# A change to a kernel

A Trainium2 kernel in raw Bass. Each change is traced through the code before it is run; then its result is given, and at the end why.

## The inputs

The reference program's inputs, by name, type and shape:

~~~text
L0_attn_a_x: float32 [1, 2048, 128]
L0_attn_a_Wq: float32 [128, 128]
L0_attn_a_bq: float32 [128]
L0_attn_a_Wk: float32 [128, 128]
L0_attn_a_bk: float32 [128]
L0_attn_a_Wv: float32 [128, 128]
L0_attn_a_bv: float32 [128]
L0_attn_a_Wp: float32 [128, 128]
L0_attn_a_bp: float32 [128]
L0_attn_b_W_qkv: float32 [128, 384]
L0_attn_b_b_qkv: float32 [384]
L0_attn_b_W_out: float32 [128, 128]
L0_attn_b_b_out: float32 [128]
L0_ffn_W_r: float32 [128, 128]
L0_ffn_W_k: float32 [128, 128]
L0_ffn_W_v: float32 [128, 128]
L0_ffn_mu_r: float32 [128]
L0_ffn_mu_k: float32 [128]
~~~

## The kernel

This version passes the check below. Parts that the changes do not touch are left out, as marked.

~~~python
from contextlib import ExitStack
import numpy as np
import concourse.bass as bass
from concourse import mybir
F32 = mybir.dt.float32
BF16 = mybir.dt.bfloat16
ALU = mybir.AluOpType
ACT = mybir.ActivationFunctionType
AX_X = mybir.AxisListType.X
P = 128
S = 2048
H, HD = 16, 8
TILES = S // P
CHUNK = 512
CHUNKS = S // CHUNK
TPC = CHUNK // P
HG = 4
GROUPS = H // HG
UNITS = GROUPS * CHUNKS
STEPS = TILES
ROWS = HG * TPC
# ... lines 22 to 27 stand in the diff
ITEMS = HG * STEPS + 2
TOTAL_ITEMS = UNITS * ITEMS
TURN_STEP = 3
RING = 4
VW = HD + 1
STRIP = 32
PARTS_Q = (0, 0, 1, 0, 2, 1)
PARTS_K = (0, 1, 0, 2, 0, 1)
MROW = 64
SCALE = float(1.0 / np.sqrt(HD))
EPS = 1e-5
ROPE_BASE = 10000.0
(BQ, BK, BQ_SWAP, BK_SWAP, MU_R, MU_K, BV, BP, B_OUT, B_QKV) = range(10)
N_COLS = 6
N_ROWS = 12
def build(nc, x_in, wq, bq, wk, bk, wv, bv, wp, bp, w_qkv, b_qkv, w_out, b_out,
          w_r, w_k, w_v, mu_r, mu_k, cos_t, sin_t, zero_rows, out):
    with ExitStack() as ctx:
        def sb(name, shape, dt):
            return ctx.enter_context(nc.sbuf_tensor(name, shape, dt))
        def sem(name):
            return ctx.enter_context(nc.semaphore(name))
        psum = ctx.enter_context(nc.psum_tensor("psum", [P, 8, CHUNK], F32))
        x = sb("x", [P, TILES, P], F32)
        xnT = sb("xnT", [P, 1 + S], F32)
        attn = sb("attn", [P, TILES, P], F32)
        xn = attn
        kst = sb("kst", [P, 2 * HG * S], BF16)
        qst = sb("qst", [P, 2, HG, CHUNKS, CHUNK], BF16)
        qflat = qst[:].rearrange("p a j c t -> p (a j c t)")
        probs = sb("probs", [P, RING, HG * CHUNK], F32)
        v_all = sb("v_all", [P, GROUPS * TILES * HG * VW], F32)
        v_unit = sb("v_unit", [P, TILES, HG, STRIP], F32)
        o_unit = sb("o_unit", [P, CHUNK], F32)
        parts = [sb("k_parts", [P, 3, S], BF16), sb("q_parts", [P, 3, S], BF16)]
        def in_probs(slot, half):
            return probs[:, slot, half * 2 * CHUNK:(half + 1) * 2 * CHUNK].rearrange("p (b t) -> p b t", b=2)
        cos = probs[:, 0, :]
        sin = probs[:, 1, :]
        comb = in_probs(2, 0)
# ... lines 68 to 74 stand in the diff
        act2 = in_probs(2, 0)
        qkv = kst[:].bitcast(F32)[:, 0:TILES * 3 * P].rearrange("p (n e) -> p n e", n=TILES)
        prod = probs
        hs = qflat.bitcast(F32)[:, 0:TILES * H * H].rearrange("p (n e) -> p n e", n=TILES)
        he = qflat.bitcast(F32)[:, TILES * H * H:2 * TILES * H * H].rearrange("p (n e) -> p n e", n=TILES)
        ctx_raw = parts[0][:].rearrange("p s t -> p (s t)").bitcast(F32)[:, 0:TPC * P].rearrange(
# ... lines 81 to 83 left out
        hrden = sb("hrden", [P, TPC * H], F32)
        wa = sb("wa", [P, 4, P], F32)
        wsw = sb("wsw", [P, 2, P], F32)
        wqkv = sb("wqkv", [P, 3 * P], F32)
# ... lines 88 to 93 stand in the diff
        bcast = sb("bcast", [P, 3, P], F32)
        ident = sb("ident", [P, P], F32)
        ident_b = sb("ident_b", [P, P], BF16)
        ones_row = sb("ones_row", [1, P], F32)
# ... lines 98 to 101 left out
        stats = sb("stats", [P, TILES, 6], F32)
        mv = sb("mv", [P, TILES, 2], F32)
        veps = sb("veps", [P, TILES], F32)
        std = sb("std", [P, TILES], F32)
        rstd = sb("rstd", [P, TILES], F32)
        mpart = sb("mpart", [P, ROWS * KC], F32)
        nmax = sb("nmax", [P, ROWS], F32)
        nmax_r = sb("nmax_r", [P, 2, ROWS], F32)
        nmax_p = sb("nmax_p", [P, ROWS, 3], BF16)
        o_tok = sb("o_tok", [P, TPC * HG, VW], F32)
# ... lines 112 to 124 stand in the diff
        weights_done = sem("weights_done")
        vectors_done = sem("vectors_done")
        dve_step = sem("dve_step")
        var_ready = sem("var_ready")
# ... lines 129 to 131 left out
        turned_copied = sem("turned_copied")
        proj_ready = sem("proj_ready")
        comb_ready = sem("comb_ready")
        hi_ready = sem("hi_ready")
        resid_ready = sem("resid_ready")
        mid_ready = sem("mid_ready")
        lo_ready = sem("lo_ready")
# ... lines 139 to 141 left out
        stack_loading = sem("stack_loading")
        stacks_ready = sem("stacks_ready")
# ... lines 144 to 162 left out
        ctx_ready = sem("ctx_ready")
        xb_ready = sem("xb_ready")
        op_ready = sem("op_ready")
        bias_step = sem("bias_step")
# ... lines 167 to 172 stand in the diff
        act_ready = sem("act_ready")
        kv_ready = sem("kv_ready")
        stored = sem("stored")
        MSTEPS = 6
        def turn_bank(c):
            return psum[:, c % 2, :]
        def proj_bank(n):
            return psum[:, 2 + n % 2, :]
# ... lines 181 to 205 left out
        def max_item(unit, half):
            if isinstance(unit, int) and unit == 0:
                return half
            return unit * ITEMS + (2 + HG * MAX_STEPS[half] + HG - 1 + half - ITEMS)
        def slot(unit, t, j):
            return item(0 if has_next_unit(unit) else UNITS - 1, t, j) % SLOTS
        def sm_banks(kc):
            return psum[:, SLOTS + 2 * kc:SLOTS + 2 + 2 * kc, :].rearrange("p b t -> p (b t)")
        acc = psum[:, 7, :]
        def max_rows(bank):
            return psum[MROW:MROW + 3, bank, :].bitcast(BF16)
        def max_slot(unit, half):
            first = isinstance(unit, int) and unit == 0
            return (half if first else item(0, MAX_STEPS[half], HG - 1) - 1) % SLOTS
        def turned_slot(last):
            return ((TOTAL_ITEMS if last else item(0, TURN_STEP, HG - 1)) + 1) % SLOTS
        def k_cols(unit, j, first, n):
# ... lines 223 to 230 stand in the diff
                body(unit, True, True, True)
            body(UNITS - 2, True, False, True)
            body(UNITS - 1, False, False, True)
        block = ctx.enter_context(nc.Block())
        @block.sync
# ... lines 236 to 242 stand in the diff
            sp.dma_start(wout[:], w_out).then_inc(w_loaded, 16)
            for i, w in enumerate((w_r, w_k, w_v)):
                sp.dma_start(wf_in[:, i, :], w).then_inc(w_loaded, 16)
            sp.dma_start(cos, cos_t).then_inc(trig_loaded, 16)
            sp.dma_start(sin, sin_t).then_inc(trig_loaded, 16)
            for n in range(2 * CHUNKS):
                c, kq = n // 2, n % 2
                sp.wait_ge(lo_ready, n + 1)
                cs = slice(c * CHUNK, (c + 1) * CHUNK)
# ... lines 252 to 275 stand in the diff
                sp.dma_start(dst, x[:, c * TPC:(c + 1) * TPC, :]).then_inc(stored, 16)
            sp.wait_ge(stored, 16 * CHUNKS)
        @block.gpsimd
        def _(pool):
            def row(slot, src):
                pool.dma_start(rows[0:1, slot, :], src).then_inc(rows_loaded, 16)
            for slot, v in ((BQ, bq), (BK, bk), (BV, bv), (BP, bp), (B_OUT, b_out), (MU_R, mu_r), (MU_K, mu_k)):
                row(slot, v.rearrange("(a d) -> a d", a=1))
            pool.dma_start(rows[0:1, B_QKV:N_ROWS, :].rearrange("p k d -> p (k d)"),
                           b_qkv.rearrange("(a d) -> a d", a=1)).then_inc(rows_loaded, 16)
            pool.memset(ident[:], 0.0).then_inc(pool_step, 1)
            pool.memset(ones_row[:], 1.0).then_inc(pool_step, 1)
            pool.wait_ge(pool_step, 2)
            pool.affine_select(out=ident[:], in_=ident[:], compare_op=ALU.not_equal, fill=1.0, base=0,
# ... lines 290 to 306 stand in the diff
                    pool.tensor_copy(
                        v_unit[:, first:first + n, :, 0:VW],
                        v_all[:, bass.ds((unit // CHUNKS) * (TILES * HG * VW) + first * HG * VW, n * HG * VW)
                              ].rearrange("p (t j e) -> p t j e", t=n, j=HG)).then_inc(v_unit_ready, 1)
# ... lines 311 to 314 left out
            pool.tensor_tensor(bias_left[:, 0, :], b_row, bias_row[:, 0, :], ALU.subtract).then_inc(bias_step, 1)
# ... lines 316 to 318 left out
            pool.tensor_tensor(bias_left[:, 1, :], bias_left[:, 0, :], bias_row[:, 1, :],
                               ALU.subtract).then_inc(bias_step, 1)
# ... lines 321 to 325 left out
            pool.tensor_tensor(x[:], x[:], bcast[:, 2, :].unsqueeze(1).to_broadcast([P, TILES, P]),
                               ALU.add).then_inc(xb_ready, 1)
        @block.scalar
        def _(act):
            act.sem_inc(ring_taken, SLOTS)
            def weights():
                act.wait_ge(w_loaded, 9 * 16)
                for i in range(2):
                    pair = wa[:, i, :].rearrange("p (n two) -> p n two", two=2)
                    swap = wsw[:, i, :].rearrange("p (n two) -> p n two", two=2)
                    act.copy(swap[:, :, 0], pair[:, :, 1])
# ... lines 337 to 345 stand in the diff
                act.wait_ge(turned, n + 1)
                act.copy(xnT[:, 1 + c * CHUNK:1 + (c + 1) * CHUNK], turn_bank(c)).then_inc(turned_copied, 1)
            def split():
                for n in range(2 * CHUNKS + 1):
                    if n < 2 * CHUNKS:
                        c, kq = n // 2, n % 2
                        act.wait_ge(comb_ready, n + 1)
                        act.copy(parts[kq][:, 0, c * CHUNK:(c + 1) * CHUNK], comb[:, n % 2, :]).then_inc(hi_ready, 1)
                    if n >= 1:
                        c, kq = (n - 1) // 2, (n - 1) % 2
                        act.wait_ge(resid_ready, n)
                        act.copy(parts[kq][:, 1, c * CHUNK:(c + 1) * CHUNK],
                                 resid[:, (n - 1) % 2, :]).then_inc(mid_ready, 1)
            def copy_max(unit, half):
                act.wait_ge(ring_ready, max_item(unit, half) + 1)
                act.copy(qst[MROW:MROW + 3, bass.ds((unit // CHUNKS) % 2, 1), 2 * half:2 * half + 2,
                             bass.ds(unit % CHUNKS, 1), :],
                         max_rows(max_slot(unit, half)).rearrange("p (a j c t) -> p a j c t", a=1, j=2, c=1)
                         ).then_inc(ring_taken, 1)
            def copy_acc(unit):
                act.wait_ge(pv_done, unit * STEPS + (STEPS + RING))
# ... lines 367 to 372 left out
            def unit_body(unit, has_next, has_second, has_before):
                for t in range(STEPS):
                    for j in range(HG):
# ... lines 376 to 380 left out
                        if j == 0:
                            act.wait_ge(pv_done, unit * STEPS + (t + 1))
                        act.activation(probs[:, t % RING, j * CHUNK:(j + 1) * CHUNK], psum[:, slot(unit, t, j), :],
                                       ACT.Exp, scale=SCALE).then_inc(ring_taken, 1)
# ... lines 385 to 389 left out
            def ffn(f):
                for c in range(CHUNKS):
                    n = CHUNKS * f + c
                    act.wait_ge(rk_ready, n + 1)
                    if c >= 2:
                        act.wait_ge(x_new, CHUNKS * (2 * f + 1) + c - 1)
                        act.wait_ge(kv_ready, n - 1)
                    act.activation(gate[:, c % 2, :], proj_bank(c), ACT.Sigmoid).then_inc(gate_ready, 1)
# ... lines 398 to 400 left out
            def head_attention():
                def exps(c):
                    act.wait_ge(hs_ready, c + 1)
                    act.activation(he[:, c * TPC:(c + 1) * TPC, :], hs[:, c * TPC:(c + 1) * TPC, :],
                                   ACT.Exp, scale=SCALE).then_inc(he_ready, 1)
                for c in range(CHUNKS):
                    for n in range(TPC * c, TPC * (c + 1)):
                        act.wait_ge(qkv_ready, n + 1)
                        act.copy(qkv[:, n, :], qkv_bank(n)).then_inc(qkv_copied, 1)
                    if c >= 1:
# ... lines 411 to 418 stand in the diff
            copy_acc(UNITS - 1)
            copy_turned_output(UNITS - 1, True)
            finish_attention(CHUNKS)
# ... lines 422 to 429 left out
        def _(dve):
            steps = [0]
            def step(ins):
                steps[0] += 1
                ins.then_inc(dve_step, 1)
# ... lines 435 to 466 stand in the diff
                for n in range(TILES):
                    last = dve.tensor_scalar(xn[:, n, :], x[:, n, :], mv[:, n, 0:1], rstd[:, n:n + 1],
                                             ALU.subtract, ALU.mult)
                    if n % TPC == TPC - 1:
                        last.then_inc(xn_ready, 1)
            def projections():
                col = (BK, BQ)
                def combine(n):
                    c, kq = n // 2, n % 2
                    cs = slice(c * CHUNK, (c + 1) * CHUNK)
                    dve.wait_ge(proj_ready, n + 1)
                    bias = cols[:, col[kq]:col[kq] + 1]
                    if n >= 1:
                        dve.wait_ge(comb_ready, n)
                    dve.scalar_tensor_tensor(out=rope1, in0=proj_bank(n), scalar=bias, in1=cos[:, cs],
                                             op0=ALU.add, op1=ALU.mult)
                    done = step(dve.scalar_tensor_tensor(
                        out=rope2, in0=swap_bank(n), scalar=cols[:, col[kq] + 2:col[kq] + 3],
                        in1=sin[:, cs], op0=ALU.add, op1=ALU.mult))
                    dve.wait_ge(dve_step, done)
                    if n >= 2:
# ... lines 488 to 515 stand in the diff
                        for i in range(TPC):
                            last = dve.tensor_tensor(
                                v_dst[:, TPC * c + i, :, :, 0:HD],
                                out_bank(c)[:, i * P:(i + 1) * P].rearrange("p (g j d) -> p g j d", g=GROUPS, j=HG),
                                bcast[:, 0, :].rearrange("p (g j d) -> p g j d", g=GROUPS, j=HG), ALU.add)
                        last.then_inc(v_used, 1)
            def take_max(unit, r, kc):
                dve.wait_ge(sm_ready, unit * ROWS * KC + (KC * r + kc + 1))
                if r == 0 and kc == 0 and not (isinstance(unit, int) and unit == 0):
                    dve.wait_ge(max_step, unit * MSTEPS - (MSTEPS - 1))
                dve.tensor_reduce(mpart[:, KC * r + kc:KC * r + kc + 1], sm_banks(kc), AX_X,
                                  ALU.max).then_inc(sm_free, 1)
            def max_parts(unit, i):
                def wait_step(k):
                    dve.wait_ge(max_step, unit * MSTEPS + k)
                if i == 0:
                    dve.wait_ge(sm_free, unit * ROWS * KC + (ROWS * KC + 2))
                    dve.tensor_reduce(nmax[:], mpart[:].rearrange("p (r k) -> p r k", k=KC), AX_X, ALU.max,
# ... lines 534 to 537 left out
                if i == 2:
                    wait_step(2)
                    dve.tensor_tensor(nmax_r[:, 0, :], nmax[:], nmax_p[:, :, 0], ALU.subtract).then_inc(max_step, 1)
# ... lines 541 to 543 left out
                if i == 4:
                    wait_step(4)
                    dve.tensor_tensor(nmax_r[:, 1, :], nmax_r[:, 0, :], nmax_p[:, :, 1],
                                      ALU.subtract).then_inc(max_step, 1)
# ... lines 548 to 550 left out
            def norm_recip(unit):
                dve.wait_ge(o_taken, unit + 1)
                dve.reciprocal(rden[:].unsqueeze(2), o_tok[:, :, HD:VW]).then_inc(rden_ready, 1)
            def norm_mul(unit):
                dve.wait_ge(rden_ready, unit + 1)
                dve.tensor_tensor(
                    attn[:, bass.ds((unit % CHUNKS) * TPC, TPC), bass.ds((unit // CHUNKS) * (HG * HD), HG * HD)
                         ].rearrange("p q (j d) -> p q j d", j=HG),
                    o_tok[:, :, 0:HD].rearrange("p (q j) d -> p q j d", q=TPC),
                    rden[:].rearrange("p (q j e) -> p q j e", q=TPC, e=1).to_broadcast([P, TPC, HG, HD]),
# ... lines 561 to 570 stand in the diff
                        if has_before and t == TURN_STEP + 1 and kc == 1:
                            norm_mul(unit - 1)
                        k = (t - (STEPS - LEAD)) * KC + kc + 1
# ... lines 574 to 586 stand in the diff
                norm_recip(UNITS - 1)
                norm_mul(UNITS - 1)
            def head_attention():
                head = qkv.rearrange("p n (h e) -> p n h e", h=H)
                done = {}
# ... lines 592 to 596 left out
                def products(i, kind, n):
# ... lines 598 to 600 left out
                    if kind == "qk":
                        dve.wait_ge(qkv_copied, n + 1)
                        shape = [P, HD, H, H]
                        in0 = head[:, n, :, 0:HD].rearrange("p h d -> p d h").unsqueeze(3).to_broadcast(shape)
# ... lines 605 to 613 left out
                    dve.tensor_tensor(dst, in0, in1, ALU.mult).then_inc(prod_ready, 1)
                def sums(i, kind, n):
# ... lines 616 to 618 left out
                    dve.tensor_reduce(ctx_raw[:, n % TPC, :], prod[:, i % RING, :].rearrange("p (g s) -> p s g", g=H),
                                      AX_X, ALU.add).then_inc(dve_summed, 1)
                def shift(i, c):
# ... lines 622 to 624 left out
                    dve.wait_ge(dve_step, got)
                    dve.tensor_tensor(hs[:, c * TPC:(c + 1) * TPC, :].rearrange("p n (h g) -> p (n h) g", h=H), sc,
                                      hmax[:].unsqueeze(2).to_broadcast([P, TPC * H, H]),
                                      ALU.subtract).then_inc(hs_ready, 1)
                def denominators(c):
# ... lines 630 to 634 left out
                    dve.wait_ge(dve_step, got)
                    done[c] = step(dve.reciprocal(hrden[:], hden[:]))
                def divide(i, c):
                    mine = TPC - dve_tiles(c)
                    dve.wait_ge(dve_step, done[c])
                    for raw, a, b, last in ((out_bank(c), 0, mine, i - dve_tiles(c)),
                                            (ctx_raw.rearrange("p n d -> p (n d)"), mine, TPC, i)):
                        wait_summed(last)
# ... lines 643 to 662 left out
            def output_projection(a):
                dve.wait_ge(xb_ready, a + 1)
                for c in range(CHUNKS):
# ... lines 666 to 684 stand in the diff
                    dve.wait_ge(kv_ready, CHUNKS * a + c + 1)
                    dve.wait_ge(gate_ready, CHUNKS * a + c + 1)
                    done = step(dve.tensor_tensor(gate[:, c % 2, :], out_bank(c), gate[:, c % 2, :], ALU.mult))
                    dve.wait_ge(dve_step, done)
                    xc = x[:, c * TPC:(c + 1) * TPC, :].rearrange("p n d -> p (n d)")
                    dve.tensor_tensor(xc, gate[:, c % 2, :], xc, ALU.add).then_inc(x_new, 1)
                for c in range(CHUNKS + 1):
                    if c < CHUNKS:
# ... lines 693 to 698 stand in the diff
            attention()
            output_projection(0)
            layer_norm(1)
# ... lines 702 to 708 left out
        def _(pe):
            pe.sem_inc(pv_done, RING)
            pe.wait_ge(ident_ready, 1)
            def setup():
                pe.wait_ge(w_loaded, 9 * 16)
                for i in range(3):
                    last = pe.transpose(out_bank(1)[:, i * P:(i + 1) * P], wf_in[:, i, :], ident[:])
                last.then_inc(weights_turned, 1)
                pe.wait_ge(rows_done, 1)
                for i in range(N_COLS):
                    pe.matmul(out_bank(0)[:, i:i + 1], rows[0:1, i, :], ones_row[0:1, 0:1], start=True, stop=True)
                for i in range(3):
                    last = pe.matmul(swap_bank(1)[:, i * P:(i + 1) * P], ones_row[:], rows[0:1, N_COLS + i, :],
                                     start=True, stop=True)
                last.then_inc(vectors_spread, 1)
            def turn(tile_of, n, c):
                if c >= 2:
                    pe.wait_ge(turned_copied, n - 1)
                for i in range(TPC):
                    last = pe.transpose(turn_bank(c)[:, i * P:(i + 1) * P], tile_of(TPC * c + i), ident[:])
                last.then_inc(turned, 1)
            def layer_norm(layer):
                for c in range(CHUNKS):
                    pe.wait_ge(xn_ready, CHUNKS * layer + c + 1)
                    turn(lambda i: xn[:, i, :], CHUNKS * (layer + (layer + 1) // 2) + c, c)
            def projections():
                w = (wa[:, 1, :], wa[:, 0, :])
                w_v = wa[:, 2, :]
                pe.wait_ge(weights_done, 1)
                pe.wait_ge(vectors_done, 1)
                for c in range(CHUNKS):
                    pe.wait_ge(turned_copied, c + 1)
                    xc = xnT[:, 1 + c * CHUNK:1 + (c + 1) * CHUNK]
                    for kq in range(2):
                        n = 2 * c + kq
                        if n >= 2:
                            pe.wait_ge(comb_ready, n - 1)
# ... lines 746 to 750 left out
                    for i in range(TPC):
                        last = pe.matmul(out_bank(c)[:, i * P:(i + 1) * P], xc[:, i * P:(i + 1) * P], w_v,
                                         start=True, stop=True)
                    last.then_inc(v_ready, 1)
            def max_scores(unit, r, kc):
                j, qt = r // TPC, r % TPC
                pe.wait_ge(sm_free, unit * ROWS * KC + (KC * r + kc + 1))
                for i in range(KW // CHUNK):
                    last = pe.matmul(sm_banks(kc)[:, i * CHUNK:(i + 1) * CHUNK], q_cols(unit, j, qt * P, P),
                                     k_cols(unit, j, kc * KW + i * CHUNK, CHUNK), start=True, stop=True)
                last.then_inc(sm_ready, 1)
# ... lines 762 to 765 left out
            def product_v(unit, t):
# ... lines 767 to 770 left out
                pe.wait_ge(ring_taken, item(unit, t, HG - 1) + (1 + SLOTS))
                for j in range(HG):
                    last = pe.matmul(acc[STRIP * j:STRIP * (j + 1), :], v_unit[:, t, j, :],
                                     probs[:, t % RING, j * CHUNK:(j + 1) * CHUNK],
                                     start=(t == 0), stop=(t == STEPS - 1))
                last.then_inc(pv_done, 1)
            def turn_output(unit, last_unit):
                pe.wait_ge(o_copied, unit + 1)
                pe.wait_ge(ring_taken, TOTAL_ITEMS - 1 + SLOTS if last_unit
                           else item(unit + 1, TURN_STEP, HG - 1) + (SLOTS - 1))
                for q in range(TPC):
                    last = pe.transpose(psum[:, turned_slot(last_unit), q * P:(q + 1) * P],
                                        o_unit[:, q * P:(q + 1) * P], ident[:])
                last.then_inc(o_turned, 1)
            def turn_max(unit, half):
                if half == 0:
                    pe.wait_ge(max_step, unit * MSTEPS + MSTEPS)
                pe.wait_ge(ring_taken, max_item(unit, half) + 1)
                for i in range(ROWS // 2):
                    last = pe.transpose(max_rows(max_slot(unit, half))[:, i * P:(i + 1) * P],
                                        nmax_p[:, half * (ROWS // 2) + i, :], ident_b[:])
# ... lines 792 to 809 stand in the diff
                    if t >= LAG:
                        if t == LAG and has_before:
                            pe.wait_ge(o_copied, unit)
# ... lines 813 to 831 stand in the diff
                for t in range(STEPS - LAG, STEPS):
                    product_v(UNITS - 1, t)
                turn_output(UNITS - 1, True)
            def head_qkv(n):
                if n < 2:
                    pe.wait_ge(turned_copied, 4 * CHUNKS)
                else:
                    pe.wait_ge(qkv_copied, n - 1)
                first = 1 + n * P
                pe.matmul(qkv_bank(n), xnT[:, first:first + P], wqkv[:], start=True, stop=False)
                pe.matmul(qkv_bank(n), ones_b[:], bias_parts[:], start=False, stop=True).then_inc(qkv_ready, 1)
            def head_attention():
                for n in range(TPC):
                    head_qkv(n)
                for i, (kind, n) in enumerate(items):
                    if kind == "qk" and n + TPC < TILES:
# ... lines 848 to 861 left out
                    for k in range(terms):
                        last = pe.matmul(dst, ident[:], prod[:, i % RING, k * w:(k + 1) * w],
                                         start=(k == 0), stop=(k == terms - 1))
                    last.then_inc(pe_summed, 1)
            def output_projection(a):
# ... lines 867 to 872 left out
                for c in range(CHUNKS):
                    pe.wait_ge(turned_copied, CHUNKS * (3 * a + 1) + c + 1)
                    if c >= 2:
                        pe.wait_ge(x_new, CHUNKS * 2 * a + c - 1)
                    for i in range(TPC):
                        first = 1 + (TPC * c + i) * P
                        last = pe.matmul(out_bank(c)[:, i * P:(i + 1) * P], xnT[:, first:first + P],
                                         (wa[:, 3, :], wout[:])[a], start=True, stop=True)
# ... lines 881 to 892 stand in the diff
                    pe.wait_ge(act_ready, CHUNKS * a + c + 1)
                    if c >= 2:
                        pe.wait_ge(x_new, CHUNKS * (2 * a + 1) + c - 1)
                    for i in range(TPC):
# ... lines 897 to 909 stand in the diff
            layer_norm(1)
            ffn(0)
            layer_norm(2)
# ... lines 913 to 917 left out
def rope_tables():
    inv_freq = (np.float32(1.0) / np.float32(ROPE_BASE) ** (np.arange(0, HD, 2, dtype=np.float32) / np.float32(HD)))
    freqs = np.arange(S, dtype=np.float32)[:, None] * inv_freq.astype(np.float32)
    cos = np.repeat(np.cos(freqs), 2, axis=-1).T
    sin = np.repeat(np.sin(freqs), 2, axis=-1).T
    sign = np.where(np.arange(HD) % 2 == 0, np.float32(-1.0), np.float32(1.0))[:, None]
# ... lines 924 to 938 left out
    named.update(rope_cos=COS, rope_sin=SIN, zero_rows=ZERO_ROWS)
# ... lines 940 to 946 left out
~~~

## The check

Each version is built for the chip and then run in the instruction-level simulator with its race detector on. The run must end, and the outputs must be finite and agree with the reference within bounds. A version can fail by a data race, a semaphore race, a deadlock, NaN or inf, wrong values, a read of memory that it has not written, or a refusal by the build. The simulator fills memory that was never written with NaN and refuses most reads of bytes that still belong to an earlier tile. The race detector takes semaphore waits and drains, with what follows from them, as order. Queue order serves between TensorE's matmuls and transposes, except in the row-tile case below; on another engine it does not order a compute instruction's write after an earlier compute instruction's read, whatever the distance. It also counts as data races, when nothing orders them, two engines on one PSUM bank and 32-partition quadrant, reads included; two matmuls from different row tiles of one tiling mode into one bank and quadrant; and two Pool instructions in which different Q7 cores both read or both write the same 16 partitions, the cores being counted from each operand's start partition. A wait on an engine's compute instruction covers its earlier compute instructions. Most reads of SBUF or PSUM bytes last written under another tensor's name are refused, padding included.

## Change 1, to the kernel above

~~~diff
--- before.py
+++ after.py
@@ -22,6 +22,7 @@
 KC = 2
 KW = S // KC
 LEAD = 4
+FIRST_LEAD = 2
 LAG = 2
 SLOTS = 3
 MAX_STEPS = (STEPS - 3, STEPS - 2)
@@ -68,7 +69,6 @@
         rope1 = in_probs(2, 1)[:, 0, :]
         rope2 = in_probs(2, 1)[:, 1, :]
         resid = in_probs(3, 0)
-        ffn_r = in_probs(0, 0)
         ffn_k = in_probs(0, 1)
         gate = in_probs(1, 0)
         relu = in_probs(1, 1)
@@ -88,6 +88,7 @@
         wout = sb("wout", [P, P], F32)
         wf_in = sb("wf_in", [P, 3, P], F32)
         wfT = sb("wfT", [P, 3, P], F32)
+        wr_mu = sb("wr_mu", [P, 2, P], F32)
         rows = sb("rows", [1, N_ROWS, P], F32)
         cols = sb("cols", [P, N_COLS], F32)
         omu = sb("omu", [P, 2], F32)
@@ -112,13 +113,14 @@
         rden = sb("rden", [P, TPC * HG], F32)
         scratch = [nc.dram_tensor("k_scratch", (3, P, S), BF16, kind="Internal").ap(),
                    nc.dram_tensor("q_scratch", (3, P, S), BF16, kind="Internal").ap()]
-        x_loaded = sem("x_loaded")
+        x_loaded = [sem(f"x_loaded_{c}") for c in range(CHUNKS)]
         w_loaded = sem("w_loaded")
         rows_loaded = sem("rows_loaded")
         trig_loaded = sem("trig_loaded")
         pool_step = sem("pool_step")
         ident_ready = sem("ident_ready")
         zeroed = sem("zeroed")
+        v_unit_cleared = sem("v_unit_cleared")
         rows_done = sem("rows_done")
         weights_turned = sem("weights_turned")
         vectors_spread = sem("vectors_spread")
@@ -167,6 +169,7 @@
         parts_spread = sem("parts_spread")
         x_new = sem("x_new")
         mixed = sem("mixed")
+        wr_mixed = sem("wr_mixed")
         rk_ready = sem("rk_ready")
         gate_ready = sem("gate_ready")
         relu_ready = sem("relu_ready")
@@ -223,8 +226,14 @@
             return kst[:, bass.ds(((unit // CHUNKS) % 2) * (HG * S) + (j * S + first), n)]
         def q_cols(unit, j, first, n):
             return qflat[:, bass.ds(((unit // CHUNKS) % 2) * (HG * S) + (unit % CHUNKS) * CHUNK + (j * S + first), n)]
-        def max_row(unit, t):
-            return (unit + 1, t + LEAD) if t < STEPS - LEAD else (unit + 2, t + LEAD - STEPS)
+        def max_work(unit, t, has_next, has_second, has_before):
+            ahead = STEPS - LEAD
+            if t >= ahead:
+                return [(unit + 2, t - ahead)] if has_second else []
+            if not has_before:
+                rest = ROWS - FIRST_LEAD
+                return [(unit + 1, FIRST_LEAD + k) for k in range(-(-t * rest // ahead), -(-(t + 1) * rest // ahead))]
+            return [(unit + 1, t + LEAD)] if has_next else []
         def attention_units(eng, body):
             body(0, True, True, False)
             with eng.Fori(1, UNITS - 2) as unit:
@@ -236,7 +245,7 @@
         def _(sp):
             for c in range(CHUNKS):
                 src = x_in[c * CHUNK:(c + 1) * CHUNK, :].rearrange("(n p) d -> p n d", p=P)
-                sp.dma_start(x[:, c * TPC:(c + 1) * TPC, :], src).then_inc(x_loaded, 16)
+                sp.dma_start(x[:, c * TPC:(c + 1) * TPC, :], src).then_inc(x_loaded[c], 16)
             for i, w in enumerate((wq, wk, wv, wp)):
                 sp.dma_start(wa[:, i, :], w).then_inc(w_loaded, 16)
             sp.dma_start(wqkv[:], w_qkv).then_inc(w_loaded, 16)
@@ -252,24 +261,29 @@
                 sp.dma_start(scratch[kq][:, :, cs].rearrange("s p t -> p s t"),
                              parts[kq][:, :, cs]).then_inc(scratch_written, 16)
             sp.wait_ge(scratch_written, 2 * CHUNKS * 16)
-            sp.wait_ge(zeroed, 1)
+            kdst = kst[:].rearrange("p (a j t) -> p a j t", a=2, j=HG)
+            qdst = qst[:].rearrange("p a j c t -> p a j (c t)")
+            loads = 0
             for g in range(GROUPS):
                 half = g % 2
-                if g >= 2:
+                if g < 2:
+                    sp.wait_ge(zeroed, g + 1)
+                else:
                     sp.wait_ge(ring_taken, SLOTS + item((g - 1) * CHUNKS, 0, 0))
-                heads = slice(g * HG * HD, (g + 1) * HG * HD)
-                kdst = kst[:].rearrange("p (a j t) -> p a j t", a=2, j=HG)
-                for slot in range(len(PARTS_K)):
-                    at = slice(HD * slot, HD * slot + HD)
-                    sp.dma_start(kdst[at, half], scratch[0][PARTS_K[slot], heads, :].rearrange(
-                        "(j d) t -> d j t", j=HG)).then_inc(stack_loading, 16)
-                    sp.dma_start(qst[at, half].rearrange("p j c t -> p j (c t)"),
-                                 scratch[1][PARTS_Q[slot], heads, :].rearrange(
-                                     "(j d) t -> d j t", j=HG)).then_inc(stack_loading, 16)
                 sp.dma_start(qst[MROW:MROW + 3, half].rearrange("p j c t -> p (j c t)").bitcast(F32),
                              zero_rows).then_inc(stack_loading, 16)
-                sp.wait_ge(stack_loading, 13 * 16 * (g + 1))
-                sp.sem_inc(stacks_ready, 1)
+                loads += 1
+                for first, last in ((0, 1), (1, HG)) if g == 0 else ((0, HG),):
+                    heads = slice((g * HG + first) * HD, (g * HG + last) * HD)
+                    for slot_row in range(len(PARTS_K)):
+                        at = slice(HD * slot_row, HD * slot_row + HD)
+                        sp.dma_start(kdst[at, half, first:last], scratch[0][PARTS_K[slot_row], heads, :].rearrange(
+                            "(j d) t -> d j t", d=HD)).then_inc(stack_loading, 16)
+                        sp.dma_start(qdst[at, half, first:last], scratch[1][PARTS_Q[slot_row], heads, :].rearrange(
+                            "(j d) t -> d j t", d=HD)).then_inc(stack_loading, 16)
+                        loads += 2
+                    sp.wait_ge(stack_loading, 16 * loads)
+                    sp.sem_inc(stacks_ready, 1)
             for c in range(CHUNKS):
                 sp.wait_ge(x_new, 3 * CHUNKS + c + 1)
                 dst = out[c * CHUNK:(c + 1) * CHUNK, :].rearrange("(n p) d -> p n d", p=P)
@@ -290,17 +304,40 @@
                                pattern=[[-1, P]], channel_multiplier=1).then_inc(pool_step, 1)
             pool.wait_ge(pool_step, 3)
             pool.tensor_copy(ident_b[:], ident[:]).then_inc(ident_ready, 1)
-            pool.memset(kst[:].bitcast(F32), 0.0).then_inc(pool_step, 1)
-            pool.memset(qflat.bitcast(F32), 0.0).then_inc(pool_step, 1)
-            pool.memset(v_unit[:], 0.0).then_inc(pool_step, 1)
-            pool.wait_ge(pool_step, 6)
-            pool.memset(kst[MROW:MROW + 3, :], 1.0).then_inc(zeroed, 1)
-            pool.wait_ge(zeroed, 1)
+            def clear_stacks(half):
+                cs = slice(half * HG * S // 2, (half + 1) * HG * S // 2)
+                pool.memset(kst[:].bitcast(F32)[:, cs], 0.0).then_inc(pool_step, 1)
+                pool.memset(qflat.bitcast(F32)[:, cs], 0.0).then_inc(pool_step, 1)
+                pool.wait_ge(pool_step, 3 + 2 * (half + 1))
+                pool.memset(kst[MROW:MROW + 3, half * HG * S:(half + 1) * HG * S], 1.0).then_inc(zeroed, 1)
+                pool.wait_ge(zeroed, half + 1)
+            def residual(n):
+                c, kq = n // 2, n % 2
+                pool.wait_ge(comb_ready, n + 1)
+                pool.wait_ge(hi_ready, n + 1)
+                if n >= 2:
+                    pool.wait_ge(lo_ready, n - 1)
+                    pool.wait_ge(mid_ready, n - 1)
+                pool.tensor_tensor(resid[:, n % 2, :], comb[:, n % 2, :],
+                                   parts[kq][:, 0, c * CHUNK:(c + 1) * CHUNK], ALU.subtract).then_inc(resid_ready, 1)
+            def low(n):
+                c, kq = n // 2, n % 2
+                pool.wait_ge(mid_ready, n + 1)
+                pool.tensor_tensor(parts[kq][:, 2, c * CHUNK:(c + 1) * CHUNK], resid[:, n % 2, :],
+                                   parts[kq][:, 1, c * CHUNK:(c + 1) * CHUNK], ALU.subtract).then_inc(lo_ready, 1)
+            clear_stacks(0)
+            for n in range(2 * CHUNKS + 1):
+                if n < 2 * CHUNKS:
+                    residual(n)
+                if n >= 1:
+                    low(n - 1)
+            clear_stacks(1)
             pool.wait_ge(vectors_done, 1)
             pool.wait_ge(xn_ready, CHUNKS)
             pool.tensor_tensor(x[:], x[:], bcast[:, 1, :].unsqueeze(1).to_broadcast([P, TILES, P]),
                                ALU.add).then_inc(xb_ready, 1)
             pool.wait_ge(v_used, CHUNKS)
+            pool.wait_ge(v_unit_cleared, 1)
             with pool.Fori(0, UNITS) as unit:
                 for first, n in ((0, TILES - LAG), (TILES - LAG, LAG)):
                     pool.wait_ge(pv_done, unit * STEPS + (RING + first + n - STEPS))
@@ -337,9 +374,16 @@
                     act.copy(swap[:, :, 1], pair[:, :, 0])
                 act.wait_ge(weights_turned, 1)
                 act.copy(wfT[:].rearrange("p k n -> p (k n)"), out_bank(1)[:, 0:3 * P]).then_inc(weights_done, 1)
+            def mixed_weights():
+                act.wait_ge(vectors_done, 1)
+                act.wait_ge(weights_done, 1)
+                act.activation(wr_mu[:, 0, :], wfT[:, 0, :], ACT.Copy, scale=cols[:, MU_R:MU_R + 1])
+                act.activation(wr_mu[:, 1, :], wfT[:, 0, :], ACT.Copy, scale=omu[:, 0:1]).then_inc(wr_mixed, 1)
             def layer_norm(layer):
                 act.wait_ge(var_ready, layer + 1)
                 act.activation(std[:], veps[:], ACT.Sqrt).then_inc(std_ready, 1)
+                if layer == 0:
+                    weights()
                 for c in range(CHUNKS):
                     copy_turned(CHUNKS * (layer + (layer + 1) // 2) + c, c)
             def copy_turned(n, c):
@@ -411,8 +455,8 @@
                         exps(c - 1)
                 exps(CHUNKS - 1)
             layer_norm(0)
-            weights()
             split()
+            mixed_weights()
             copy_max(0, 0)
             copy_max(0, 1)
             attention_units(act, unit_body)
@@ -435,32 +479,41 @@
                 return steps[0]
             dve.sem_inc(sm_free, 2)
             dve.sem_inc(o_done, 1)
+            dve.memset(v_unit[:], 0.0).then_inc(v_unit_cleared, 1)
             dve.memset(xnT[:, 0:1], 0.0)
             step(dve.memset(v_all[:].rearrange("p (n e) -> p n e", e=VW)[:, :, HD:VW], 1.0))
-            def vectors():
+            def swap_rows():
                 dve.wait_ge(rows_loaded, 8 * 16)
                 pair = rows[0:1, BQ:BK + 1, :].rearrange("p k (n two) -> p k n two", two=2)
                 swap = rows[0:1, BQ_SWAP:BK_SWAP + 1, :].rearrange("p k (n two) -> p k n two", two=2)
                 dve.tensor_copy(swap[:, :, :, 0], pair[:, :, :, 1])
                 dve.tensor_copy(swap[:, :, :, 1], pair[:, :, :, 0]).then_inc(rows_done, 1)
+            def vectors():
                 dve.wait_ge(vectors_spread, 1)
                 dve.tensor_copy(bcast[:].rearrange("p k n -> p (k n)"), swap_bank(1)[:, 0:3 * P])
                 done = step(dve.tensor_copy(cols[:], out_bank(0)[:, 0:N_COLS]))
                 dve.wait_ge(dve_step, done)
                 dve.tensor_scalar(omu[:], cols[:, MU_R:MU_K + 1], -1.0, 1.0, ALU.mult, ALU.add).then_inc(vectors_done, 1)
+            stats_step = {}
+            def statistics(layer, c):
+                if c < CHUNKS:
+                    if layer == 0:
+                        dve.wait_ge(x_loaded[c], 16)
+                    else:
+                        dve.wait_ge(x_new, CHUNKS * (layer - 1) + c + 1)
+                    for n in range(TPC * c, TPC * (c + 1)):
+                        stats_step[layer, c] = step(dve.bn_stats(stats[:, n, :], x[:, n, :]))
+                if c >= 1:
+                    dve.wait_ge(dve_step, stats_step[layer, c - 1])
+                    for n in range(TPC * (c - 1), TPC * c):
+                        stats_step[layer] = step(dve.bn_aggr(mv[:, n, :], stats[:, n, :]))
             def layer_norm(layer):
-                for n in range(TILES):
-                    if n % TPC == 0:
-                        if layer == 0:
-                            dve.wait_ge(x_loaded, 16 * CHUNKS)
-                        else:
-                            dve.wait_ge(x_new, CHUNKS * (layer - 1) + n // TPC + 1)
-                    done = step(dve.bn_stats(stats[:, n, :], x[:, n, :]))
-                dve.wait_ge(dve_step, done)
-                for n in range(TILES):
-                    done = step(dve.bn_aggr(mv[:, n, :], stats[:, n, :]))
-                dve.wait_ge(dve_step, done)
+                for c in range(CHUNKS + 1) if layer == 0 else (CHUNKS - 1, CHUNKS):
+                    statistics(layer, c)
+                dve.wait_ge(dve_step, stats_step[layer])
                 dve.tensor_scalar(veps[:], mv[:, :, 1], EPS, None, ALU.add).then_inc(var_ready, 1)
+                if layer == 0:
+                    swap_rows()
                 dve.wait_ge(std_ready, layer + 1)
                 done = step(dve.reciprocal(rstd[:], std[:]))
                 dve.wait_ge(dve_step, done)
@@ -488,28 +541,10 @@
                         dve.wait_ge(resid_ready, n - 1)
                         dve.wait_ge(hi_ready, n - 1)
                     dve.tensor_tensor(comb[:, n % 2, :], rope1, rope2, ALU.add).then_inc(comb_ready, 1)
-                def residual(n):
-                    c, kq = n // 2, n % 2
-                    dve.wait_ge(hi_ready, n + 1)
-                    if n >= 2:
-                        dve.wait_ge(lo_ready, n - 1)
-                        dve.wait_ge(mid_ready, n - 1)
-                    dve.tensor_tensor(resid[:, n % 2, :], comb[:, n % 2, :],
-                                      parts[kq][:, 0, c * CHUNK:(c + 1) * CHUNK], ALU.subtract).then_inc(resid_ready, 1)
-                def low(n):
-                    c, kq = n // 2, n % 2
-                    dve.wait_ge(mid_ready, n + 1)
-                    dve.tensor_tensor(parts[kq][:, 2, c * CHUNK:(c + 1) * CHUNK], resid[:, n % 2, :],
-                                      parts[kq][:, 1, c * CHUNK:(c + 1) * CHUNK], ALU.subtract).then_inc(lo_ready, 1)
                 dve.wait_ge(trig_loaded, 32)
-                for n in range(2 * CHUNKS + 2):
-                    if n < 2 * CHUNKS:
-                        combine(n)
-                    if 1 <= n <= 2 * CHUNKS:
-                        residual(n - 1)
-                    if n >= 2:
-                        low(n - 2)
-                    if n % 2 == 1 and n < 2 * CHUNKS:
+                for n in range(2 * CHUNKS):
+                    combine(n)
+                    if n % 2 == 1:
                         c = n // 2
                         dve.wait_ge(v_ready, c + 1)
                         v_dst = v_all[:].rearrange("p (g t j e) -> p t g j e", g=GROUPS, t=TILES, j=HG)
@@ -561,10 +596,9 @@
                     ALU.mult).then_inc(o_done, 1)
             def unit_body(unit, has_next, has_second, has_before):
                 for t in range(STEPS):
-                    there = has_next if t < STEPS - LEAD else has_second
+                    work = max_work(unit, t, has_next, has_second, has_before)
                     for kc in range(KC):
-                        if there:
-                            v, r = max_row(unit, t)
+                        for v, r in work[:1]:
                             take_max(v, r, kc)
                         if has_before and t == TURN_STEP + 1 and kc == 0:
                             norm_recip(unit - 1)
@@ -574,13 +608,16 @@
                         if has_next and 0 <= k < MSTEPS // 2:
                             max_parts(unit + 1, 2 * k)
                             max_parts(unit + 1, 2 * k + 1)
+                    for v, r in work[1:]:
+                        for kc in range(KC):
+                            take_max(v, r, kc)
             def attention():
                 for r in range(ROWS):
                     for kc in range(KC):
                         take_max(0, r, kc)
                 for i in range(MSTEPS):
                     max_parts(0, i)
-                for r in range(LEAD):
+                for r in range(FIRST_LEAD):
                     for kc in range(KC):
                         take_max(1, r, kc)
                 attention_units(dve, unit_body)
@@ -666,19 +703,17 @@
                     dve.wait_ge(op_ready, CHUNKS * a + c + 1)
                     xc = x[:, c * TPC:(c + 1) * TPC, :].rearrange("p n d -> p (n d)")
                     dve.tensor_tensor(xc, out_bank(c), xc, ALU.add).then_inc(x_new, 1)
+                    if c >= 1:
+                        statistics(2 * a + 1, c - 1)
             def ffn(a):
-                layer = 2 * a + 1
                 def mixes(c):
                     dve.wait_ge(turned_copied, CHUNKS * (3 * a + 2) + c + 1)
                     if c >= 2:
                         dve.wait_ge(rk_ready, CHUNKS * a + c - 1)
                     cur = xnT[:, 1 + c * CHUNK:1 + (c + 1) * CHUNK]
                     prev = xnT[:, c * CHUNK:(c + 1) * CHUNK]
-                    dve.tensor_scalar(ffn_r[:, c % 2, :], cur, cols[:, MU_R:MU_R + 1], None, ALU.mult)
                     done = step(dve.tensor_scalar(ffn_k[:, c % 2, :], cur, cols[:, MU_K:MU_K + 1], None, ALU.mult))
                     dve.wait_ge(dve_step, done)
-                    dve.scalar_tensor_tensor(out=ffn_r[:, c % 2, :], in0=prev, scalar=omu[:, 0:1],
-                                             in1=ffn_r[:, c % 2, :], op0=ALU.mult, op1=ALU.add)
                     dve.scalar_tensor_tensor(out=ffn_k[:, c % 2, :], in0=prev, scalar=omu[:, 1:2],
                                              in1=ffn_k[:, c % 2, :], op0=ALU.mult, op1=ALU.add).then_inc(mixed, 1)
                 def gated(c):
@@ -693,6 +728,8 @@
                         mixes(c)
                     if c >= 1:
                         gated(c - 1)
+                    if c >= 2 and a == 0:
+                        statistics(2, c - 2)
             layer_norm(0)
             vectors()
             projections()
@@ -792,18 +829,17 @@
                 last.then_inc(ring_ready, 1)
             def unit_body(unit, has_next, has_second, has_before):
                 for t in range(STEPS):
-                    there = has_next if t < STEPS - LEAD else has_second
-                    v, r = max_row(unit, t)
+                    work = max_work(unit, t, has_next, has_second, has_before)
                     if t == STEPS - LEAD and has_second:
-                        pe.wait_ge(stacks_ready, (unit + 2) // CHUNKS + 1)
-                    if there:
+                        pe.wait_ge(stacks_ready, (unit + 2) // CHUNKS + 2)
+                    for v, r in work[:1]:
                         max_scores(v, r, 0)
                     if t == TURN_STEP + 1 and has_before:
                         pe.wait_ge(o_taken, unit)
                     scores(unit, t, 0)
                     scores(unit, t, 1)
                     scores(unit, t, 2)
-                    if there:
+                    for v, r in work[:1]:
                         max_scores(v, r, 1)
                     if has_next and t in MAX_STEPS:
                         turn_max(unit + 1, MAX_STEPS.index(t))
@@ -813,19 +849,22 @@
                         product_v(unit, t - LAG)
                     elif has_before:
                         product_v(unit - 1, t + (STEPS - LAG))
+                    for v, r in work[1:]:
+                        max_scores(v, r, 0)
+                        max_scores(v, r, 1)
                     if t == TURN_STEP and has_before:
                         turn_output(unit - 1, False)
                     scores(unit, t, 3)
             def attention():
-                pe.wait_ge(stacks_ready, 1)
                 for r in range(ROWS):
+                    if r in (0, TPC):
+                        pe.wait_ge(stacks_ready, 1 + r // TPC)
                     for kc in range(KC):
                         max_scores(0, r, kc)
-                for r in range(LEAD):
+                for r in range(FIRST_LEAD):
                     for kc in range(KC):
                         max_scores(1, r, kc)
-                    if r == 1:
-                        turn_max(0, 0)
+                turn_max(0, 0)
                 turn_max(0, 1)
                 pe.wait_ge(ring_taken, SLOTS + 2)
                 attention_units(pe, unit_body)
@@ -881,12 +920,15 @@
                     last.then_inc(op_ready, 1)
             def ffn(a):
                 def gates(c):
-                    pe.wait_ge(mixed, CHUNKS * a + c + 1)
+                    pe.wait_ge(turned_copied, CHUNKS * (3 * a + 2) + c + 1)
                     if c >= 2:
                         pe.wait_ge(relu_ready, CHUNKS * a + c - 1)
                     for i in range(TPC):
-                        pe.matmul(proj_bank(c)[:, i * P:(i + 1) * P], ffn_r[:, c % 2, i * P:(i + 1) * P],
-                                  wfT[:, 0, :], start=True, stop=True)
+                        for k in range(2):
+                            first = (TPC * c + i) * P + 1 - k
+                            pe.matmul(proj_bank(c)[:, i * P:(i + 1) * P], xnT[:, first:first + P],
+                                      wr_mu[:, k, :], start=(k == 0), stop=(k == 1))
+                    pe.wait_ge(mixed, CHUNKS * a + c + 1)
                     pe.matmul(swap_bank(c), wfT[:, 1, :], ffn_k[:, c % 2, :], start=True,
                               stop=True).then_inc(rk_ready, 1)
                 def values(c):
@@ -897,13 +939,15 @@
                         last = pe.matmul(out_bank(c)[:, i * P:(i + 1) * P], act2[:, c % 2, i * P:(i + 1) * P],
                                          wfT[:, 2, :], start=True, stop=True)
                     last.then_inc(kv_ready, 1)
+                if a == 0:
+                    pe.wait_ge(wr_mixed, 1)
                 for c in range(CHUNKS + 1):
                     if c < CHUNKS:
                         gates(c)
                     if c >= 1:
                         values(c - 1)
+            setup()
             layer_norm(0)
-            setup()
             projections()
             attention()
             output_projection(0)
~~~

### Trace

1. The diff in order.
   - FIRST_LEAD=2 is added.
   - ffn_r is dropped, and wr_mu [P,2,P] is added (1 KiB per partition).
   - x_loaded becomes four semaphores; v_unit_cleared and wr_mixed are new.
   - max_row becomes max_work.
   - SP loads group 0 in two parts, with stacks_ready raised twice and zeroed per half.
   - Pool clears the stacks by halves and takes over residual and low.
   - ACT runs weights() inside layer_norm(0) and adds mixed_weights.
   - DVE clears v_unit, splits swap_rows from vectors, chunks the statistics, loses residual and low, and changes the take_max schedule.
   - DVE spreads layer 1-3 statistics over output_projection and ffn.
   - PE follows max_work, moves the turn_max(0,·) calls, reads xnT in gates, and runs setup() first.

2. Start-up order: can it lock?
   - PE setup waits for ident_ready and w_loaded 144 (4+1+1+3 = 9 loads), then raises weights_turned. It then waits for rows_done.
   - DVE raises var_ready, then swap_rows waits for rows_loaded 128 (8 loads) and raises rows_done, before it waits for std_ready.
   - ACT raises std_ready before weights(). No circle exists.
   - ACT reads out_bank(1) while PE writes out_bank(0) and swap_bank(1). Projections wait for weights_done and vectors_done before reusing them.

3. Statistics.
   - Layer 0 runs c=0..4: chunk c waits for x_loaded[c] at 16, and aggregation trails by one behind a dve_step wait.
   - Layer 1: output_projection(0) calls c=0,1,2 and layer_norm(1) calls 3 and 4, so aggregates 0,1 then 2,3 are made. The wait values are x_new 1..4.
   - Layer 2: ffn(0) at c=2,3,4 gives 0,1,2 after gated(0..3), with x_new 5..8. Layer 3 uses 9..12.
   - Does a new bn_aggr overwrite mv while an older xn instruction reads it? Queue order would not serve on DVE. For layer 2 the first bn_aggr is at c=3, after `dve.wait_ge(dve_step, done)` in mixes and gated, whose instructions follow layer_norm(1), so those reads are covered. The stats buffer is freed by the wait on stats_step[layer].

4. Pool and the stacks.
   - pool_step is 3 before clear_stacks(0). The waits are 5 and 7, matching two increments per half.
   - kst in F32 has 8192 columns; cs is 0:4096 and 4096:8192, matching bf16 halves of 8192.
   - The memset at partition 64 uses other Q7 cores than the full ones. `wait_ge(pool_step, ...)` stands before it and `wait_ge(zeroed, half + 1)` after it, so both neighbours are ordered.

5. residual and low on Pool.
   - residual(0) waits for comb_ready 1 and hi_ready 1. residual(2) adds lo_ready 1 and mid_ready 1, freeing resid[0] from low(0) and the ACT copy. residual(7) waits for 6 on both.
   - low(n) waits for mid_ready n+1; ACT reached that through resid_ready n+1, so Pool's own write is ordered too.
   - combine(2) waits for resid_ready 1 and hi_ready 1 before overwriting comb[0].
   - Order on Pool is residual 0, residual 1, low 0, residual 2, and so on. ACT does hi(1) before mid(0), so each wait has an earlier supplier.
   - Both inputs and the output are SBUF, with no PSUM operand.

6. What did lo_ready cover while it was a DVE increment? It followed the last v addition from out_bank(3).
   - Now stacks_ready rests on Pool's low(7), which rests on combine(7), and DVE's c=3 v addition comes after combine(7). Can PE overwrite its bank?
   - PE's first max_scores writes banks 3-6. The definition of out_bank is left out. Turn uses 0-1 and proj 2-3; with swap and out as the remaining pairs in that order, out_bank(3) is bank 7, while out_bank(2) is bank 6.
   - The bank 6 addition (c=2) precedes combine(6), so it is covered. Bank 7 is acc; product_v needs the v_unit copies, which Pool issues after `pool.wait_ge(v_used, CHUNKS)`. The exact PE wait on them is in left-out lines.
   - ACT's exponentials over comb and resid in probs follow scores, stacks_ready and scratch_written, hence Pool's last read.

7. v_unit: DVE clears it, Pool waits for v_unit_cleared before its first copy, and PE follows Pool. The zero padding is written under its own name.

8. SP loads.
   - Group 0: 1+12 = 13 loads, wait 208, stacks_ready 1; then 25 loads, wait 400, stacks_ready 2. Group 1: 38 loads, stacks_ready 3. Each wait covers everything issued.
   - PE waits for 1 at r=0 (head 0) and 2 at r=4 (head 1). At unit 2, t=12 it waits for (4)//4+2 = 3, which is right; unit 14 is the last unit and asks for no more.
   - The second part writes heads 1-3 while head 0 is read; these columns are disjoint. The half-1 clearing is disjoint from group 0 as well, and SP waits for zeroed 2.

9. max_work for unit 0: rest=14, ahead=12.
   - t=0 gives rows 2,3; t=1 gives 4; t=5 gives 8; t=6 gives 9,10; t=11 gives 15. All of 2..15 occur once.
   - max_parts(1,0) at t=11, kc=1 follows the sole row 15.
   - PE order at t=0 is (2,0),(2,1),(3,0),(3,1), and DVE's is identical. PE's (3,0) waits for sm_free 32+7 = 39, given by take_max(1,2,0).
   - In the prologue, max_scores(1,0..1) can drain because DVE finishes max_parts(0,·) first. turn_max(0,0) and (0,1) wait for ring_taken 1 and 2, already met by the initial 3, and for max_step 6.

10. The gate product.
    - ACT scales wfT rows by MU_R and by omu after vectors_done; wr_mixed on the second activation covers the first. PE waits for it before gates.
    - Tile 0 reads xnT 1:129 with k=0 and 0:128 with k=1, that is, current and previous. Tile 15 ends at 2049 and 2048. The sum equals the old mixed input times the weights.
    - Column 0 was cleared by DVE long before xn_ready.
    - turned_copied 8+c+1 covers the chunk; the start/stop pairs are sequential per column block, so a later start clearing the bank's bits harms no open group.
    - For c=0 and 1, earlier ACT readers of banks 2-3 are covered by turned_copied. For c>=2 the relu_ready wait stays.
    - Rewriting xnT waits for a later PE transpose, which covers these matmuls.

11. Space: the printed tensors sum to about 183 KiB with wr_mu, against 208 KiB usable (the Trainium skill's SBUF size table). The left-out small tensors leave a wide margin.

12. Weighing: no fault was followed to a failure. The riskiest access is PE's overwriting of the V product's banks once lo_ready no longer implies DVE's last addition; `pool.wait_ge(v_used, CHUNKS)` ahead of the v_unit copies closes it for bank 7. What remains is that the bank map and product_v's first waits are left out. The forecast is a pass.

Verdict before the run: it passes the check (chance of passing: 86 in 100).

### Result

The version passed the check.

## Why change 1 passed

A near version failed with a data race:

~~~text
RaceCondition: Serialization hazard (Pool instruction with Q7 core 0 writing SBUF partitions 64-79 then Pool instruction with Q7 core 4 writing SBUF partitions 64-79): the earlier instruction is Pool instruction #20 and engine Pool is only synchronized with Pool instructions through #19 when the current instruction issues; two Q7 cores both reading, or both writing, the same 16 SBUF partitions at the same time can corrupt data and hang the Pool engine (seen on trn2 hardware). Make the Pool engine wait for the earlier instruction's completion before it issues the current one.
Earlier instruction:
[cut]
~~~

From that version to this one:

~~~diff
--- before.py
+++ after.py
@@ -233,5 +233,5 @@
             if not has_before:
                 rest = ROWS - FIRST_LEAD
-                return [(unit + 1, FIRST_LEAD + k) for k in range(t * rest // ahead, (t + 1) * rest // ahead)]
+                return [(unit + 1, FIRST_LEAD + k) for k in range(-(-t * rest // ahead), -(-(t + 1) * rest // ahead))]
             return [(unit + 1, t + LEAD)] if has_next else []
         def attention_units(eng, body):
@@ -311,4 +311,5 @@
                 pool.wait_ge(pool_step, 3 + 2 * (half + 1))
                 pool.memset(kst[MROW:MROW + 3, half * HG * S:(half + 1) * HG * S], 1.0).then_inc(zeroed, 1)
+                pool.wait_ge(zeroed, half + 1)
             def residual(n):
                 c, kq = n // 2, n % 2
~~~

The easiest place to break was the Pool order in `clear_stacks`. The memset of `kst[MROW:MROW + 3, ...]` starts at partition 64, so its Q7 core 0 writes there. The next Pool instruction after `clear_stacks(0)` is `residual(0)`, a full-partition `tensor_tensor` into `resid`, in which core 4 writes partitions 64-79. Its own waits, on `comb_ready` and `hi_ready`, are met by DVE and ACT and say nothing about the memset.

Only `pool.wait_ge(zeroed, half + 1)` makes Pool wait for that completion. The near version lacked it. The other changed line, the rounding in `max_work`, orders only PE and DVE work and cannot make a Pool message. By the code it mends a second fault: rounded down, rows 14 and 15 both fall at t=11 of unit 0, so `max_parts(1, 0)` would wait on DVE for `sm_free` 66 before DVE takes row 15. The message names core 0 and then core 4 writing partitions 64-79, with Pool synchronized only through the instruction before the earlier one. The pair is likely this memset and `residual(0)`. `pool.wait_ge(pool_step, 3 + 2 * (half + 1))` orders only the full memsets before the partition-64 one.

The rule comes from the check and the message, which count cores from each operand's start partition. The Trainium skill's GPSIMD page adds that consecutive Pool instructions are no barrier between cores. In the starting kernel `pool.wait_ge(zeroed, 1)` stood after the same memset.

On a chip. No chip run of this version is shown, and a pass in the simulator leaves that open.

The trace in hindsight. The forecast was right. Step 4 decided it: it named the different cores and the waits on both sides of the partition-64 memset.

Step 8 is false in "unit 14 is the last unit": `UNITS` is 4 × 4 = 16, so the last is 15. Unit 14 makes no request because `body(UNITS - 2, True, False, True)` gives it no second; the last request is at unit 13, (13+2)//4+2 = 5, which equals the five increments of `stacks_ready`.

Step 6 guessed the map of the swap and out banks and rested on left-out waits before `product_v`; step 12 repeats that. The pass settles the doubt for the checker: no unordered access was reported there. Step 12 ranked that bank above the Pool pair, the place where the near version failed.

To carry over. When Pool work is moved or inserted after a Pool instruction that starts at a partition other than 0, count the Q7 cores from each operand's start partition. Then look for a Pool wait or an explicit Pool drain that covers the earlier instruction's completion, since waits on other engines' semaphores need not cover it.
